# A change to a kernel

A Trainium2 kernel in raw Bass. Each change is traced through the code before it is run; then its result is given, and at the end why.

## The inputs

From the reference program:

~~~python
kernel_name = 'mk_gnn_preln_d4_gnn_r16_8eb32e'
~~~

The reference program's inputs, by name, type and shape:

~~~text
x: float32 [3125, 256]
src: int32 [103125]
dst: int32 [103125]
edge_type_64: int32 [103125]
edge_type_8: int32 [103125]
node_type_4: int32 [3125]
L0_gnn_k_linears: float32 [4, 256, 256]
L0_gnn_q_linears: float32 [4, 256, 256]
L0_gnn_v_linears: float32 [4, 256, 256]
L0_gnn_a_linears: float32 [4, 256, 256]
L0_gnn_relation_att: float32 [8, 4, 64, 64]
L0_gnn_relation_msg: float32 [8, 4, 64, 64]
L0_gnn_relation_pri: float32 [8, 4]
L0_gnn_skip: float32 [4]
L1_gnn_weight: float32 [256, 256]
L1_gnn_attn_l: float32 [4, 64]
L1_gnn_attn_r: float32 [4, 64]
L2_gnn_W_gc: float32 [256, 256]
L2_gnn_b_gc: float32 [256]
L2_gnn_W_res: float32 [256, 256]
L2_gnn_b_res: float32 [256]
L2_gnn_Wg: float32 [256, 64]
L2_gnn_bg: float32 [64]
L2_gnn_w1: float32 [64, 256, 512]
L2_gnn_b1: float32 [64, 512]
L2_gnn_w2: float32 [64, 512, 256]
L2_gnn_b2: float32 [64, 256]
L2_gnn_gamma: float32 [256]
L2_gnn_beta: float32 [256]
L3_gnn_query_emb: float32 [256]
L3_gnn_Wq: float32 [256, 256]
L3_gnn_bq: float32 [256]
L3_gnn_Wk: float32 [256, 256]
L3_gnn_bk: float32 [256]
L3_gnn_Wv: float32 [256, 256]
L3_gnn_bv: float32 [256]
L3_gnn_rel_w: float32 [64, 64]
L3_gnn_Wo: float32 [256, 256]
L3_gnn_bo: float32 [256]
L3_gnn_gamma: float32 [256]
L3_gnn_beta: float32 [256]
~~~

## The kernel

This version passes the check below. Parts that the changes do not touch are left out, as marked.

~~~python
import concourse.bass as bass
from concourse import mybir
from contextlib import ExitStack, contextmanager
F32, BF16, I32, U32 = mybir.dt.float32, mybir.dt.bfloat16, mybir.dt.int32, mybir.dt.uint32
ALU, ACT, AX = mybir.AluOpType, mybir.ActivationFunctionType, mybir.AxisListType
P = 128
N, E, D = 3125, 103125, 256
H, DK = 4, 64
NT, R8, R64 = 4, 8, 64
NB = -(-N // P)
NBP = NB + 1
NP = NBP * P
G = 4
SL = 6
EW = P * G
EP = E + EW
NI = -(-(E // EW + NB + 1) // 12) * 12
BI = 4
# ... lines 19 to 25 left out
HV = DK + 1
EX, HID, CAP = 64, 512, 1024
NTILE = N * 2 // P + EX
SLOTS = NTILE * P
# ... lines 30 to 55 left out
def rows(t, start, count=P):
    return t[bass.ds(start, count), :]
def at_least(eng, sem, count):
    if not isinstance(count, int) or count > 0:
# ... lines 60 to 64 left out
def run_ahead(eng, times, body):
    body(0, True)
    with eng.Fori(1, times - 1) as i:
        body(snap(eng, i + 0), True)
    body(times - 1, False)
def snap(eng, v):
    return v if isinstance(v, int) else eng.snap(v)
# ... lines 72 to 91 left out
def layer0_nodes(nc, A, T, K):
    with Stage(nc, "l0n") as S:
# ... lines 94 to 136 left out
        ra = S.sb("ra", [DK, 2, R8, 2, DK])
        rk = S.sb("rk", [P, 2, R8, DK])
        rv = S.sb("rv", [P, 2, R8, DK])
# ... lines 140 to 155 left out
        pB = [S.ps(f"pB{j}", [P, R8, DK]) for j in range(2)]
# ... lines 157 to 159 left out
        w_in, ra_in, rk_ps, rk_done = S.sem("w_in"), S.sem("ra_in"), S.sem("rk_ps"), S.sem("rk_done")
# ... lines 161 to 178 left out
        def _(sp):
# ... lines 180 to 190 left out
            for hh in range(2):
                for j in range(2):
                    sp.dma_start(ra[:, j, :, hh, :], A["L0_gnn_relation_att"][:, 2 * j + hh, :, :].rearrange("r d e -> d r e")).then_inc(ra_in, 16)
                    sp.dma_start(rv[hh * DK:(hh + 1) * DK, j, :, :],
                                 A["L0_gnn_relation_msg"][:, 2 * j + hh, :, :].rearrange("r d e -> d r e")).then_inc(ra_in, 16)
                    with nc.allow_non_contiguous_dma(reason="8 x 4 numbers"):
                        sp.dma_start(pri[hh * DK:(hh + 1) * DK, j, :],
                                     A["L0_gnn_relation_pri"][:, 2 * j + hh].rearrange("(o r) -> o r", o=1).to_broadcast([DK, R8])).then_inc(ra_in, 16)
            for w, a in ((wq, "q"), (wk, "k"), (wv, "v")):
                sp.dma_start(w[:, :, :, :].rearrange("p t c n -> p (t c) n"),
                             A[f"L0_gnn_{a}_linears"].rearrange("t (c p) n -> p (t c) n", p=P)).then_inc(w_in, 16)
# ... lines 202 to 205 left out
            def load(i):
                for u in range(2):
                    at_least(sp, x_used[u], i)
                    r = snap(sp, (2 * i + u) * P)
                    sp.dma_start(x[:, u, :], rows(T["x0"], r)).then_inc(x_in[u], 16)
                    sp.dma_start(mk[:, u, :], rows(T["tmask"], r)).then_inc(x_in[u], 16)
            def step(i, more):
                n = snap(sp, i + 1)
                if more:
                    load(n)
                for u in range(2):
                    r = snap(sp, (2 * i + u) * P)
# ... lines 218 to 220 left out
                    sp.dma_start(rows(T["q0"], r), q3[:, u, :, :].rearrange("p j n -> p (j n)")).then_inc(tab_out[u], 16)
                    sp.dma_start(rows(T["table0"].rearrange("(n r) c -> n (r c)", r=R8), r),
# ... lines 223 to 227 left out
            sp.dma_start(T["xslot"][0:SLOTS, :].rearrange("(b p) n -> p b n", p=P), zero[:, :].unsqueeze(1).to_broadcast([P, NTILE, D])).then_inc(stored, 16)
# ... lines 229 to 232 left out
            with sp.Fori(2, STEPS - 1) as i:
                step(snap(sp, i + 0), True)
# ... lines 235 to 240 left out
        def _(pool):
# ... lines 242 to 267 left out
            for i in range(NI):
                e0 = pool.value_load(K["items"][0:1, 0, i:i + 1], min_val=0, max_val=E)
                pool.dma_start(K["recs"][:, i, :, :].rearrange("p g c -> p (g c)"),
                               T["rec"][bass.ds(e0, EW), :].rearrange("(p g) c -> p (g c)", g=G)).then_inc(recs_in, 16)
            pool.wait_ge(recs_in, 16 * (NI + 1))
        @block.vector
        def _(dve):
# ... lines 275 to 291 left out
            def relations():
                dve.wait_ge(ra_in, 16 * 12)
                dve.tensor_scalar(pri[:, :, :], pri[:, :, :], DK ** -0.5, None, ALU.mult)
                dve.drain()
                for j in range(2):
                    dve.wait_ge(rk_ps, j + 1)
                    last = dve.tensor_tensor(rk[:, j, :, :], pB[j][:, :, :], pri[:, j, :].unsqueeze(2).to_broadcast([P, R8, DK]), ALU.mult)
# ... lines 299 to 376 left out
            def onehots(k):
                at_least(dve, oh_used, k)
                c0 = snap(dve, k * (HS * HG))
                for c in range(HS):
                    for out, w, v in ((ohl, P, lof), (ohh, NBP, hif)):
                        last = dve.tensor_tensor(out[c].rearrange("p (g k) -> p g k", g=HG), K["iota"][0:EC, 0:w].unsqueeze(1).to_broadcast([EC, HG, w]),
                                                 v[:, bass.ds(c0 + c * HG, HG)].unsqueeze(2).to_broadcast([EC, HG, w]), ALU.is_equal)
                last.then_inc(oh_built, 1)
            def masked(i):
                for u in range(2):
                    dve.wait_ge(x_in[u], snap(dve, (i + 1) * 32))
                    normalise(nc, dve, x[:, u, :], st[:, u, :], mv[:, u, :], h[:, u, :], var_ready[u], root_ready[u], snap(dve, i + 1))
# ... lines 389 to 393 left out
            def step(i, more):
                n = snap(dve, i + 1)
                if more:
                    masked(n)
                for u in range(2):
                    at_least(dve, tab_out[u], snap(dve, i * 32))
# ... lines 400 to 414 left out
            with dve.Fori(FIRST, STEPS - 1) as i:
                step(snap(dve, i + 0), True)
                onehots(snap(dve, i - (FIRST - 1)))
# ... lines 418 to 423 left out
        def _(pe):
            pe.wait_ge(consts, 1)
            pe.wait_ge(ra_in, 16 * 12)
            for j in range(2):
                for r in range(R8):
                    last = pe.transpose(pB[j][:, r, :], ra[:, j, r, :, :].rearrange("p a e -> p (a e)"), K["ident"][0:DK, 0:DK])
                last.then_inc(rk_ps, 1)
            pe.wait_ge(w_in, 48)
            pe.wait_ge(rk_done, 2)
            def turn_rows(i):
                for u in range(2):
                    pe.wait_ge(hm_ready[u], snap(pe, i + 1))
                    at_least(pe, hT_ready, snap(pe, 2 * i + u))
# ... lines 437 to 439 left out
            def step(i, more):
                n = snap(pe, i + 1)
                pe.wait_ge(hT_ready, snap(pe, 2 * i + 2))
# ... lines 443 to 454 left out
                for u in range(2):
                    for c in range(8):
                        k, j, hh = c // 4, c // 2 % 2, c % 2
                        at_least(pe, big_out, snap(pe, i * 16 + (u * 8 + c - 1)))
                        pe.matmul(pB[c % 2][:, :, :].rearrange("p r d -> p (r d)"), kv[hh * DK:(hh + 1) * DK, 2 * k + j, u, :],
                                  (rk, rv)[k][hh * DK:(hh + 1) * DK, j, :, :].rearrange("p r d -> p (r d)"), start=True, stop=True).then_inc(big_ps, 1)
# ... lines 461 to 472 left out
            def degrees(k):
                pe.wait_ge(oh_built, snap(pe, k + 1))
# ... lines 475 to 486 left out
            with pe.Fori(FIRST, STEPS - 1) as i:
                step(snap(pe, i + 0), True)
                degrees(snap(pe, i - FIRST))
# ... lines 490 to 493 left out
        def _(act):
            def roots(i):
                for u in range(2):
                    root(nc, act, mv[:, u, :], K["eps"], var_ready[u], root_ready[u], snap(act, i + 1))
            def turned(i):
                for u in range(2):
                    act.wait_ge(t_ps[u], snap(act, i + 1))
                    act.activation(hT[:, :, u, :], pT[:, :, :], ACT.Copy).then_inc(hT_ready, 1)
            def step(i, more):
                n = snap(act, i + 1)
# ... lines 504 to 508 left out
                act.activation(qs[:, :, :].rearrange("p u n -> p (u n)"), pQ[:, :], ACT.Copy)
                act.activation(kv[:, :, :, :], pKV[:, :, :, :], ACT.Copy).then_inc(kv_ready, 1)
                if more:
                    turned(n)
                for u in range(2):
                    at_least(act, tab_out[u], snap(act, i * 32))
                    for c in range(8):
                        k, hd = c // 4, c % 4
                        act.wait_ge(big_ps, snap(act, i * 16 + (u * 8 + c + 1)))
                        act.activation(tab[:, u, :, k, hd * DK:(hd + 1) * DK], pB[c % 2][:, :, :], ACT.Copy).then_inc(big_out, 1)
                    act.wait_ge(big_out, snap(act, i * 16 + (u * 8 + 8)))
# ... lines 520 to 528 left out
def attention_items(nc, name, table, ridx, q, agg, T, K, rel=None):
    with Stage(nc, name) as S:
        SK = 10
        VS = 3
        first = rel is None
# ... lines 534 to 549 left out
        fac = S.sb("fac", [P, 2, H, BI])
# ... lines 551 to 553 left out
        vw = S.sb("vw", [P, VS, G, H, HV])
        part = S.sb("part", [P, H, HV])
        acc = S.sb("acc", [P, BI, H, HV])
# ... lines 557 to 564 left out
        pR = pD[:, 0:G * DK].rearrange("p (g d) -> p g d", g=G)
# ... lines 566 to 570 left out
        sh_ps, z_ready, fac_ready, w_ready, ohf_ready = (S.sem(k) for k in ("sh_ps", "z_ready", "fac_ready", "w_ready", "ohf_ready"))
        vwa_ready, vwd_ready, a_ps, part_done, item_done = (S.sem(k) for k in ("vwa_ready", "vwd_ready", "a_ps", "part_done", "item_done"))
        key_done, ohrT_ready = S.sem("key_done"), S.sem("ohrT_ready")
        if first:
# ... lines 575 to 581 left out
        else:
            relw = S.sb("relw", [R64, 3, DK], BF16)
# ... lines 584 to 588 left out
        def live(m):
            return 0 <= m < NBT
        @block.sync
        def _(sp):
            if first:
# ... lines 594 to 602 left out
            def load_rows(m):
# ... lines 604 to 606 left out
                if not first:
# ... lines 608 to 610 left out
            def load_queries(n):
                b0 = sp.value_load(K["items"][0:1, 1, n:n + 1], min_val=0, max_val=NB * P)
                if n >= QS:
                    sp.wait_ge(qe_ps, n - QS + 1)
                sp.dma_start(qb[:, n % QS, :, :].rearrange("p j n -> p (j n)"), q[bass.ds(b0, P), :]).then_inc(q_in[n % QS], 16)
            def store(n):
                b0 = sp.value_load(K["items"][0:1, 1, n:n + 1], min_val=0, max_val=NB * P)
                ends = sp.value_load(K["items"][0:1, 5, n:n + 1], min_val=0, max_val=1)
                sp.wait_ge(item_done, n + 1)
                sp.dma_start(agg[bass.ds(b0, P), :], acc[:, n % BI, :, :].rearrange("p h c -> p (h c)"), cond=ends).then_inc(stored[n % BI], 16)
            load_rows(0)
            load_queries(0)
            if first:
                for h in range(H):
                    sp.dma_start(K["pen"][bass.ds(h, BI * G, H), :, 1:P + 1], T["drow"].rearrange("(m k) p -> k m p", k=BI * G)).then_inc(pen_in, 16)
# ... lines 626 to 636 left out
        def _(pool):
# ... lines 638 to 641 left out
            pool.memset(acc[:, BI - 1, :, :], 0.0)
            if first:
# ... lines 644 to 647 left out
            for n in range(NI):
# ... lines 649 to 651 left out
                for g in range(G):
                    pool.indirect_dma_start(kv[:, n % SK, g, :], None, table[:, :],
                                            bass.IndirectOffsetOnAxis(ap=K["recs"][:, n, g, ridx:ridx + 1], axis=0)).then_inc(kv_ready[n % SK], 16)
        @block.vector
        def _(dve):
            dve.wait_ge(consts, 1)
            if first:
# ... lines 659 to 676 left out
            def turned_onehots(m):
# ... lines 678 to 682 left out
                if not first:
                    dve.wait_ge(erow_in, 16 * (m + 1))
                    dve.tensor_scalar(ohrT[:, m % 2, :, :].rearrange("p k e -> p (k e)"), erow[:, :], K["pidx"][0:R64, 0:1], None, ALU.is_equal).then_inc(ohrT_ready, 1)
            def keys(n):
                dve.wait_ge(kv_ready[n % SK], 16 * G * (n // SK + 1))
                dve.wait_ge(qe_ps, n + 1)
                if not first:
                    key = kv[:, n % SK, :, 0:D].rearrange("p g (h d) -> p g h d", h=H)
                    dve.tensor_tensor(key, key, pR.unsqueeze(2).to_broadcast([P, G, H, DK]), ALU.add).then_inc(key_done, 1)
            def products(n):
                if not first:
# ... lines 694 to 699 left out
            def run_max(m):
                dve.wait_ge(s_ps, m + 1)
                if first and m == 0:
                    dve.wait_ge(pen_set, 1)
                dve.tensor_tensor_scan(run[:, :], K["pen"][:, m, 0:P], pS, 0.0, ALU.add, ALU.max).then_inc(run_done, 1)
            def run_ends(m):
                dve.wait_ge(run_done, m + 1)
                if m >= 1:
                    dve.wait_ge(fl_ps, m)
                dve.scalar_tensor_tensor(out=fl[:, :], in0=K["pen"][:, m, 1:P + 1], scalar=0.0, in1=run[:, :], op0=ALU.is_lt, op1=ALU.mult).then_inc(fl_ready, 1)
            def candidates(m):
                dve.wait_ge(m_ps, m + 1)
                dve.tensor_copy(cand[:, :, :, :], pM[:, :, :, 1, :])
                dve.drain()
                dve.tensor_tensor(cand[:, :, :, :], pM[:, :, :, 0, :], cand[:, :, :, :], ALU.subtract).then_inc(cand_done, 1)
                if m >= 1:
                    dve.tensor_copy(ch[:, :, 0], mxb[:, (m - 1) % 2, :, BI])
            def block_max(m):
                dve.wait_ge(cand_done, m + 1)
                dve.tensor_reduce(ch[:, :, 1:BI + 1].rearrange("p h i -> p i h"), cand[:, :, :, :].rearrange("p i g h -> p i h g"), AX.X, ALU.max).then_inc(ch_done, 1)
            def node_max(m):
                dve.wait_ge(ch_done, m + 1)
                dve.tensor_tensor_scan(mxb[:, m % 2, :, :].rearrange("p h i -> p (h i)"), K["pn"][:, m, :, :].rearrange("p h i -> p (h i)"),
                                       ch[:, :, :].rearrange("p h i -> p (h i)"), 0.0, ALU.add, ALU.max).then_inc(mx_ready, 1)
            def drop(m):
                dve.wait_ge(mx_ready, m + 1)
                dve.tensor_tensor(df[:, m % 2, :, :], mxb[:, m % 2, :, 0:BI], mxb[:, m % 2, :, 1:BI + 1], ALU.subtract).then_inc(d1_done, 1)
            def drop_new(m):
                dve.wait_ge(d1_done, m + 1)
                dve.scalar_tensor_tensor(out=df[:, m % 2, :, :], in0=K["pn"][:, m, :, 1:BI + 1], scalar=2.0, in1=df[:, m % 2, :, :], op0=ALU.mult, op1=ALU.add).then_inc(df_ready, 1)
            def shifted(m):
                dve.wait_ge(sh_ps, m + 1)
                if m >= 1:
                    dve.wait_ge(w_ready, m)
                dve.tensor_tensor(z[:, :], sc[:, m % 2, :], pSh.rearrange("p k h -> p (k h)"), ALU.subtract).then_inc(z_ready, 1)
            def weigh(n):
                m, j, v = n // BI, n % BI, n % VS
                dve.wait_ge(w_ready, m + 1)
                if n >= VS:
                    dve.wait_ge(a_ps, n - VS + 1)
                dve.tensor_copy(vw[:, v, :, :, DK], w[:, m % 2, j, :, :])
                dve.tensor_tensor(vw[:, v, AW:G, :, 0:DK], kv[:, n % SK, AW:G, D:2 * D].rearrange("p g (h d) -> p g h d", h=H),
                                  w[:, m % 2, j, AW:G, :].unsqueeze(3).to_broadcast([P, G - AW, H, DK]), ALU.mult).then_inc(vwd_ready, 1)
            def rescale(n):
                m, j = n // BI, n % BI
                dve.wait_ge(fac_ready, m + 1)
                if n:
                    dve.wait_ge(item_done, n)
                dve.tensor_tensor(part[:, :, :], acc[:, (n - 1) % BI, :, :], fac[:, m % 2, :, j].unsqueeze(2).to_broadcast([P, H, HV]), ALU.mult).then_inc(part_done, 1)
            def merge(n):
                dve.wait_ge(part_done, n + 1)
                dve.wait_ge(a_ps, n + 1)
                if n >= BI:
                    dve.wait_ge(stored[n % BI], 16 * (n // BI))
                dve.tensor_tensor(acc[:, n % BI, :, :], part[:, :, :], pA[n % 2][:, 0:H * HV].rearrange("p (h c) -> p h c", h=H), ALU.add).then_inc(item_done, 1)
            turned_onehots(0)
            for t in range(-BI, NI + BI):
                m, j = divmod(t, BI)
                n, r, x = t + BI, t - 3, t - 1
                if first and t == -2:
                    dve.wait_ge(pen_in, 16 * H)
                    dve.tensor_tensor(K["pen"][:, :, 1:P], K["pen"][:, :, 1:P], K["pen"][:, :, 2:P + 1], ALU.subtract).then_inc(pen_d, 1)
                    dve.wait_ge(pen_d, 1)
                    dve.tensor_scalar(K["pen"][:, :, 1:P], K["pen"][:, :, 1:P], 0.0, -BIG, ALU.is_lt, ALU.mult)
                    dve.memset(K["pen"][:, :, P:P + 1], -BIG)
                    dve.drain().then_inc(pen_set, 1)
                if live(m) and j == 1:
                    candidates(m)
                    block_max(m)
                if 0 <= r < NI:
                    rescale(r)
                if live(m) and j == 1:
                    node_max(m)
                if n < NI:
                    keys(n)
                    products(n)
                if live(m) and j == 0:
                    run_max(m)
                if live(m) and j == 1:
                    drop(m)
                if 0 <= r < NI:
                    merge(r)
                if live(m) and j == 0:
                    run_ends(m)
                if live(m) and j == 1:
                    shifted(m)
                    drop_new(m)
                if n < NI:
                    scores(n)
                if j == 2 and m + 2 < NBT:
                    turned_onehots(m + 2)
                if j == 3 and m + 1 < NBT:
                    onehots(m + 1)
                if 0 <= x < NI:
                    weigh(x)
        @block.tensor
        def _(pe):
            pe.wait_ge(consts, 1)
            if first:
                pe.wait_ge(rows_bf, 1)
                for c in range(8):
                    k = P if c < 7 else LAST
                    last = pe.transpose(pT[0][0:k, c, :], K["dlb"][:, :, :].rearrange("p i g -> p (i g)")[:, c * P:c * P + k], K["identb"][:, :])
                last.then_inc(rows_ps, 1)
                for c in range(8):
                    k = P if c < 7 else LAST
                    last = pe.transpose(pT[1][0:k, c, :], etb[:, c * P:c * P + k], K["identb"][:, :])
# ... lines 807 to 810 left out
            def queries(n):
# ... lines 812 to 819 left out
                if not first:
# ... lines 821 to 854 left out
            def sums(n):
# ... lines 856 to 858 left out
                if n >= 2:
                    pe.wait_ge(item_done, n - 1)
                for g in range(G):
                    last = pe.matmul(pA[n % 2][:, 0:H * HV], ohf[:, n % 2, g, :], vw[:, v, g, :, :].rearrange("p h c -> p (h c)"), start=(g == 0), stop=(g == G - 1))
                last.then_inc(a_ps, 1)
            queries(0)
            for t in range(-BI, NI + BI):
                m, j = divmod(t, BI)
                n = t + BI
                if live(m) and j == 0:
                    turn_scores(m)
                if live(m) and j == 1:
                    shift(m)
                if n + 1 < NI:
                    queries(n + 1)
                if live(m) and j == 0:
                    turn_ends(m)
                    spread(m)
                if 0 <= t - 2 < NI:
                    sums(t - 2)
        @block.scalar
        def _(act):
            if first:
                act.wait_ge(rows_ps, 1)
                act.activation(dT[:, 0, 0:7, :], pT[0][:, 0:7, :], ACT.Copy)
                act.activation(dT[0:LAST, 0, 7, :], pT[0][0:LAST, 7, :], ACT.Copy).then_inc(rows_T, 1)
                act.wait_ge(rows_ps, 2)
                act.activation(dT[:, 1, 0:7, :], pT[1][:, 0:7, :], ACT.Copy)
                act.activation(dT[0:LAST, 1, 7, :], pT[1][0:LAST, 7, :], ACT.Copy).then_inc(rows_T, 1)
            def widen(n):
                m, j = n // BI, n % BI
                act.wait_ge(oh_ready, m + 1)
                if n >= 2:
                    act.wait_ge(a_ps, n - 1)
                act.activation(ohf[:, n % 2, :, :], oh[:, m % 2, G * j:G * j + G, :], ACT.Copy).then_inc(ohf_ready, 1)
            def weigh(n, g0, g1):
                m, j, v = n // BI, n % BI, n % VS
                act.wait_ge(w_ready, m + 1)
                if n >= VS:
                    act.wait_ge(a_ps, n - VS + 1)
                for g in range(g0, g1):
                    for h in range(H):
                        last = act.activation(vw[:, v, g, h, 0:DK], kv[:, n % SK, g, D + h * DK:D + (h + 1) * DK], ACT.Copy, scale=w[:, m % 2, j, g, h:h + 1])
                if g1 == AW:
                    last.then_inc(vwa_ready, 1)
            def turned_ends(m):
                act.wait_ge(fl_ps, m + 1)
                if m >= 1:
                    act.wait_ge(m_ps, m)
                act.activation(flT[:, :, :, :].rearrange("p c k h -> p k c h"), pFL, ACT.Copy).then_inc(flT_ready, 1)
            def weights(m):
                act.wait_ge(df_ready, m + 1)
                if m >= 2:
                    act.wait_ge(part_done, BI * (m - 1))
                act.activation(fac[:, m % 2, :, :], df[:, m % 2, :, :], ACT.Exp).then_inc(fac_ready, 1)
                act.wait_ge(z_ready, m + 1)
                if m >= 2:
                    act.wait_ge(vwd_ready, BI * (m - 1))
                act.activation(w[:, m % 2, :, :, :].rearrange("p i g h -> p (i g h)"), z[:, :], ACT.Exp).then_inc(w_ready, 1)
            for t in range(0, NI + 1):
                m, j = divmod(t, BI)
                y = t - 1
                if live(m) and j == 1:
                    weights(m)
                if y >= 0:
                    widen(y)
                    weigh(y, 0, 1)
                if live(m) and j == 0:
                    turned_ends(m)
                if y >= 0:
                    weigh(y, 1, AW)
def layer12_nodes(nc, A, T, K, M):
    WX = D + 2 * H
    with Stage(nc, "l12n") as S:
        TB = 4
        AT = (0, 2, 8, 14, 20, NBP)
        GT = (0, 4, 8, 12, 16, 20, 24, NBP)
        NA, NG = len(AT) - 1, len(GT) - 1
        GW = 4
        wa = S.sb("wa", [P, 2, NT, D])
        wx = S.sb("wx", [P, 2, WX])
        att = S.sb("att", [P, 2, D])
        wtmp = S.sb("wtmp", [P, 2, 2, D])
        big = S.sb("big", [P, NBP, WX])
        rden = S.sb("rden", [P, NBP, H])
        aT = S.sb("aT", [P, 2, 2, P])
        hT = S.sb("hT", [P, 2, 2, P])
        tb = S.sb("tb", [P, TB, WX])
        st = S.sb("st", [P, NBP, 6])
        mv = S.sb("mv", [P, NBP, 4])
        si = S.sb("si", [P, NBP], I32)
        di = S.sb("di", [P, NBP], I32)
        gs = S.sb("gs", [P, NBP, H])
        z = S.sb("z", [P, NBP, H])
        al = S.sb("al", [P, NBP, H])
        sm = S.sb("sm", [P, NBP, 2])
        pr = S.sb("pr", [P, GW, H, DK])
        tm = S.sb("tm", [P, GW, DK])
        st2 = S.sb("st2", [P, NBP, 6])
        mv2 = S.sb("mv2", [P, NBP, 4])
        hs = S.sb("hs", [P, 2, GW, D])
        x, h, h2 = M["xx"], M["agg"][:, :, 0:D], M["h2"]
        ag = big[:, :, 0:H * HV].rearrange("p b (h c) -> p b h c", h=H)
        gd = big
        pT = S.ps("pT", [P, 4, P])
        pO = [S.ps(f"pO{u}", [P, NT, D]) for u in range(2)]
        pH = S.ps("pH", [P, 4, P])
# ... lines 966 to 978 left out
        def _(sp):
# ... lines 980 to 985 left out
            for t in range(NBP):
                sp.wait_ge(tb_ready, t + 1)
                sp.dma_start(rows(T["table1"], t * P), tb[:, t % TB, :]).then_inc(tb_out[t % TB], 16)
                sp.dma_start(rows(T["tablel"], t * P), tb[:, t % TB, D:D + H]).then_inc(tb_out[t % TB], 16)
# ... lines 990 to 998 left out
        def _(pool):
# ... lines 1000 to 1002 left out
            for t in range(NBP):
                j = t // GW
                pool.indirect_dma_start(gd[:, t, :], None, T["table1"][:, :], bass.IndirectOffsetOnAxis(ap=di[:, t:t + 1], axis=0)).then_inc(g_in[j], 16)
                pool.indirect_dma_start(gs[:, t, :], None, T["tablel"][:, :], bass.IndirectOffsetOnAxis(ap=si[:, t:t + 1], axis=0)).then_inc(g_in[j], 16)
        @block.vector
        def _(dve):
            def scale(j):
                a, b = AT[j], AT[j + 1]
                dve.wait_ge(ag_in[j], 16)
                dve.tensor_scalar(rden[:, a:b, :], ag[:, a:b, :, DK], 1e-30, None, ALU.max)
# ... lines 1013 to 1015 left out
                dve.tensor_tensor(h[:, a:b, :].rearrange("p b (h d) -> p b h d", h=H), ag[:, a:b, :, 0:DK],
                                  rden[:, a:b, :].unsqueeze(3).to_broadcast([P, b - a, H, DK]), ALU.mult).then_inc(scaled, 1)
# ... lines 1018 to 1046 left out
            scale(0)
            head_weights()
            for t in range(NBP + 2):
                for j in range(1, NA):
                    if t == max(AT[j] - 4, 1):
                        scale(j)
# ... lines 1053 to 1066 left out
            def heads_mean(j):
# ... lines 1068 to 1075 left out
                dve.tensor_tensor(pr[:, 0:b - a, :, :], gd[:, a:b, 0:D].rearrange("p b (h d) -> p b h d", h=H),
                                  al[:, a:b, :].unsqueeze(3).to_broadcast([P, b - a, H, DK]), ALU.mult)
# ... lines 1078 to 1081 left out
                dve.tensor_tensor(xs, xs, tm[:, 0:b - a, :].unsqueeze(2).to_broadcast([P, b - a, H, DK]), ALU.add).then_inc(x2_ready, 1)
# ... lines 1083 to 1150 left out
        def _(act):
# ... lines 1152 to 1154 left out
            with nc.allow_non_contiguous_dma(reason="the ends of the first 3328 edges, once"):
                for t, a in ((si, "src"), (di, "dst")):
                    act.dma_start(t[:, :], A[a][0:NP].rearrange("(b p) -> p b", p=P)).then_inc(edges_in, 16)
            def turned(t):
# ... lines 1159 to 1161 left out
                act.activation(aT[:, t % 2, :, :], pT[:, 0:2, :], ACT.Copy).then_inc(aT_ready, 1)
# ... lines 1163 to 1170 left out
            def projected(t):
# ... lines 1172 to 1174 left out
                act.activation(tb[:, t % TB, :], pX[t % 2][:, 0:WX], ACT.Copy).then_inc(tb_ready, 1)
# ... lines 1176 to 1184 left out
            def positive(j):
# ... lines 1186 to 1188 left out
                for t in range(a, b):
                    act.wait_ge(n_ready, t + 1)
                    last = act.activation(hs[:, j % 2, t - a, :], h[:, t, :], ACT.Relu, scale=K["rdego"][:, t:t + 1])
# ... lines 1192 to 1203 left out
def sum_items(nc, name, table, A, T, K, M):
    with Stage(nc, name) as S:
        W = D + 1
# ... lines 1207 to 1210 left out
        acc = S.sb("acc", [P, SL, W])
# ... lines 1212 to 1214 left out
        row_ready, oh_ready, a_ps, item_done, filed = (many(k) for k in ("row_ready", "oh_ready", "a_ps", "item_done", "filed"))
# ... lines 1216 to 1220 left out
        def _(pool):
            pool.memset(row[:, :, :, D:W], 1.0)
            pool.memset(acc[:, SL - 1, :], 0.0)
            pool.drain().then_inc(consts, 1)
            pool.wait_ge(idx_ready, 1)
            for i in range(NI):
# ... lines 1227 to 1229 left out
                for g in range(G):
                    pool.indirect_dma_start(row[:, s, g, 0:D], None, table[:, :],
                                            bass.IndirectOffsetOnAxis(ap=idx[:, i, g:g + 1], axis=0)).then_inc(row_ready[s], 16)
        @block.vector
        def _(dve):
# ... lines 1235 to 1244 left out
            def add(i):
                s, n = turn(i)
                before = (s - 1) % SL
                if i:
                    dve.wait_ge(item_done[before], (i - 1) // SL + 1)
# ... lines 1250 to 1252 left out
                dve.scalar_tensor_tensor(out=acc[:, s, :], in0=acc[:, before, :], scalar=K["itf"][:, i, 1:2], in1=pA[s % 2][:, 0:W],
                                         op0=ALU.mult, op1=ALU.add).then_inc(item_done[s], 1)
# ... lines 1255 to 1262 left out
        def _(pe):
            pe.wait_ge(consts, 1)
            for i in range(NI):
# ... lines 1266 to 1268 left out
                if i >= 2:
                    pe.wait_ge(item_done[(i - 2) % SL], (i - 2) // SL + 1)
# ... lines 1271 to 1274 left out
        def _(act):
            for i in range(NI):
                s, n = turn(i)
                b = act.value_load(K["items"][0:1, 2, i:i + 1], min_val=0, max_val=NB)
                act.wait_ge(item_done[s], n + 1)
                if i:
                    act.wait_ge(filed[(s - 1) % SL], (i - 1) // SL + 1)
                last = act.activation(all_agg[:, bass.ds(b, 1), :].rearrange("p b c -> p (b c)"), acc[:, s, :], ACT.Copy)
                last.then_inc(filed[s], 1)
        @block.sync
        def _(sp):
# ... lines 1286 to 1290 left out
            sp.dma_start(M["bg"][:, :], A["L2_gnn_bg"].rearrange("(o n) -> o n", o=1).to_broadcast([P, EX])).then_inc(next_in, 16)
            sp.wait_ge(next_in, 16 * 6)
def route(nc, A, T, K, M):
    with Stage(nc, "gate") as S:
# ... lines 1295 to 1299 left out
        lg = S.sb("lg", [P, NBP, EX])
        v8 = S.sb("v8", [P, NBP, 8])
        i8 = S.sb("i8", [P, NBP, 8], U32)
        live = S.sb("live", [P, NBP])
# ... lines 1304 to 1307 left out
        oh = S.sb("oh", [P, 2, EX, NBP], BF16)
        picked = S.sb("picked", [P, EX, NBP])
        again = S.sb("again", [P, EX, NBP])
        upto = S.sb("upto", [P, EX, NBP], BF16)
        before = S.sb("before", [P, P], BF16)
        ones = S.sb("ones", [P, P], BF16)
        ps = S.sb("ps", [P, EX, NBP])
        pr = S.sb("pr", [P, 2, EX, NBP])
# ... lines 1316 to 1323 left out
        cc = S.sb("cc", [EX, 1])
        s8 = S.sb("s8", [EX, CAP // P])
        nt = S.sb("nt", [EX, 1])
        ts = S.sb("ts", [EX, 2])
        dg = S.sb("dg", [EX, EX])
        ji = S.sb("ji", [EX, NTILE], I32)
        jf = S.sb("jf", [EX, NTILE])
        s8i = S.sb("s8i", [EX, CAP // P], I32)
        sr = S.sb("sr", [P, EX])
        tf = S.sb("tf", [1, 2, NTILE])
        EB = EX // 4
# ... lines 1335 to 1347 left out
        def _(pool):
# ... lines 1349 to 1351 left out
            pool.iota(ji[:, :], pattern=[[1, NTILE]], base=0, channel_multiplier=0)
# ... lines 1353 to 1358 left out
            for t in range(NBP):
                for k in range(2):
                    pool.indirect_dma_start(T["xslot"][:, :], bass.IndirectOffsetOnAxis(ap=to[:, t, k:k + 1], axis=0), xx[:, t, :], None).then_inc(sent, 16)
            pool.wait_ge(sent, 16 * 2 * NBP)
        @block.vector
        def _(dve):
            dve.tensor_scalar(rd[:, :], agg[:, :, D], 1.0, None, ALU.max).then_inc(clipped, 1)
            dve.tensor_tensor(bias[:, 0, :], bias[:, 0, :], bias[:, 1, :], ALU.add)
            dve.tensor_reduce(live[:, :], K["mask"][:, :, 0, :], AX.X, ALU.add)
# ... lines 1368 to 1378 left out
            def logits(t):
                dve.wait_ge(l_ps, t + 1)
                dve.tensor_tensor(lg[:, t, :], pL[t % 2][:, 0:EX], bg[:, :], ALU.add).then_inc(lg_ready, 1)
# ... lines 1382 to 1399 left out
            alive = live[:, :].unsqueeze(2).to_broadcast([P, NBP, 2])
# ... lines 1401 to 1404 left out
            for k in range(2):
                last = dve.tensor_tensor(oh[:, k, :, :], K["iota"][:, 0:EX].unsqueeze(2).to_broadcast([P, EX, NBP]),
                                         ef[:, :, k].unsqueeze(1).to_broadcast([P, EX, NBP]), ALU.is_equal)
# ... lines 1408 to 1418 left out
            dve.tensor_scalar(cc[:, :], pCount[0:EX, 0:1], float(CAP), None, ALU.min)
# ... lines 1420 to 1423 left out
            dve.tensor_copy(ts[:, 0:1], pFirst[0:EX, 0:1])
            dve.drain()
            dve.tensor_tensor(ts[:, 1:2], ts[:, 0:1], nt[:, :], ALU.add)
            dve.tensor_scalar(dg[:, :], K["ident"][0:EX, 0:EX], ts[:, 0:1], float(FAR), ALU.mult, ALU.mult)
# ... lines 1428 to 1431 left out
            dve.tensor_copy(sr[:, :], pBase[:, 0:EX])
            dve.tensor_scalar(tf[:, 0, :], pTiles[0:1, 0:NTILE], float(EX - 1), None, ALU.min)
            dve.tensor_scalar(tf[:, 1, :], pTiles[0:1, 0:NTILE], float(EX), None, ALU.is_lt)
            dve.drain()
            dve.tensor_copy(K["tiles"][:, :, :], tf[:, :, :])
# ... lines 1437 to 1442 left out
            dve.tensor_tensor(pr[:, :, :, :], oh[:, :, :, :], ps[:, :, :].unsqueeze(1).to_broadcast([P, 2, EX, NBP]), ALU.mult)
# ... lines 1444 to 1477 left out
        def _(act):
            act.wait_ge(clipped, 1)
            act.activation(rd[:, :], rd[:, :], ACT.Sqrt).then_inc(rooted, 1)
            def turned(t):
# ... lines 1482 to 1484 left out
                act.activation(mT[:, t % 2, :, :].rearrange("p c k -> p (c k)"), pT[t % 2][:, :], ACT.Copy).then_inc(mT_ready, 1)
            def turned_xx(t):
# ... lines 1487 to 1489 left out
                act.activation(xT[:, t % 2, :, :].rearrange("p c k -> p (c k)"), pT2[t % 2][:, 0:2 * P], ACT.Copy).then_inc(xT_ready, 1)
# ... lines 1491 to 1498 left out
        def _(pe):
# ... lines 1500 to 1521 left out
            def logits(t):
                pe.wait_ge(xT_ready, t + 1)
                if t >= 2:
                    pe.wait_ge(lg_ready, t - 1)
                for c in range(2):
                    last = pe.matmul(pL[t % 2][:, 0:EX], xT[:, t % 2, c, :], wg[:, c, :], start=(c == 0), stop=(c == 1))
                last.then_inc(l_ps, 1)
            for t in range(NBP + 3):
                if t < NBP:
                    turn(t)
                if 0 <= t - 1 < NBP:
                    residual(t - 1)
                if 0 <= t - 2 < NBP:
                    turn_xx(t - 2)
                if 0 <= t - 3 < NBP:
                    logits(t - 3)
            pe.wait_ge(bf_ready, 1)
            pe.wait_ge(consts, 1)
            pe.wait_ge(upto_ready, 1)
            pe.matmul(pCount[0:EX, 0:1], upto[:, :, NBP - 1], ones[:, 0:1], start=True, stop=True).then_inc(count_ps, 1)
            flat = lambda a: a.rearrange("p e t -> p (e t)")
            pe.wait_ge(lg_ready, NBP)
            for b in range(4):
                out = wide[:, b, 0:EB * NBP]
                e = slice(b * EB, (b + 1) * EB)
                pe.matmul(out, before[:, :], flat(oh[:, 0, e, :]), start=True, stop=False)
                pe.matmul(out, before[:, :], flat(oh[:, 1, e, :]), start=False, stop=False)
                last = pe.matmul(out, ones[:, :], flat(upto[:, e, :]), start=False, stop=True)
            last.then_inc(rank_ps, 1)
            pe.wait_ge(nt_ready, 1)
            pe.matmul(pFirst[0:EX, 0:1], K["upper"][0:EX, 0:EX], nt[:, :], start=True, stop=True).then_inc(first_ps, 1)
            pe.wait_ge(dg_ready, 1)
            pe.matmul(pBase[:, 0:EX], K["ones"][0:EX, :], dg[:, :], start=True, stop=True)
            pe.matmul(pTiles[0:1, 0:NTILE], K["ones"][0:EX, 0:1], jf[:, :], start=True, stop=True).then_inc(base_ps, 1)
def experts(nc, A, T, K):
    with Stage(nc, "exp") as S:
        HC = HID // P
        U = 8
        w1 = S.sb("w1", [P, U, 2, HID])
        w2 = S.sb("w2", [P, U, HC, D])
        b1 = S.sb("b1", [HC, U, P])
        b2 = S.sb("b2", [P, U, D])
        x = S.sb("x", [P, U, D])
        xT = S.sb("xT", [P, U, 2, P])
        b1T = S.sb("b1T", [P, U, HC])
        h1 = S.sb("h1", [P, U, HC, P])
        y = S.sb("y", [P, U, D])
        zero = S.sb("zero", [P, D])
        pX = [S.ps(f"pX{u}", [P, 4, P]) for u in range(2)]
        pH = [S.ps(f"pH{u}", [P, HC, P]) for u in range(2)]
        pY = [S.ps(f"pY{u}", [P, 512]) for u in range(2)]
        w_in, stored = S.sems_of("w_in", U), S.sems_of("stored", U)
        x_ps, xT_ready, h_ps, h_ready, y_ps, y_ready = (S.sem(k) for k in ("x_ps", "xT_ready", "h_ps", "h_ready", "y_ps", "y_ready"))
        turn, zeroed, dump = S.sem("turn"), S.sem("zeroed"), S.sem("dump")
        block = S.block()
        def need(eng, sem, i, u):
            at_least(eng, sem, snap(eng, i * U + (u + 1)))
        @block.sync
        def _(sp):
            sp.wait_ge(zeroed, 1)
            sp.dma_start(T["yslot"][SLOTS:SLOTS + P, :], zero[:, :]).then_inc(dump, 16)
            def load(i, u):
                e = sp.value_load(K["tiles"][0:1, 0, bass.ds(i * U + u, 1)], min_val=0, max_val=EX - 1)
                live = sp.value_load(K["tiles"][0:1, 1, bass.ds(i * U + u, 1)], min_val=0, max_val=1)
                need(sp, y_ready, i - 1, u)
                sp.sem_inc(turn, 1)
                sp.dma_start(w1[:, u, :, :], A["L2_gnn_w1"][bass.ds(e, 1), :, :].rearrange("e (p c) n -> p (e c) n", c=2), cond=live).then_inc(w_in[u], 16)
                sp.dma_start(w2[:, u, :, :], A["L2_gnn_w2"][bass.ds(e, 1), :, :].rearrange("e (c p) n -> p (e c) n", p=P), cond=live).then_inc(w_in[u], 16)
                sp.dma_start(x[:, u, :], rows(T["xslot"], snap(sp, (i * U + u) * P)), cond=live).then_inc(w_in[u], 16)
                sp.dma_start(b1[:, u, :], A["L2_gnn_b1"][bass.ds(e, 1), :].rearrange("e (m p) -> (e m) p", p=P)).then_inc(w_in[u], 16)
                sp.dma_start(b2[:, u, :], A["L2_gnn_b2"][bass.ds(e, 1), :].to_broadcast([P, D]), cond=live).then_inc(w_in[u], 16)
            for u in range(U):
                load(0, u)
            def step(i):
                for u in range(U):
                    r = snap(sp, (i * U + u) * P)
                    need(sp, y_ready, i, u)
                    sp.sem_inc(turn, 1)
                    sp.dma_start(rows(T["yslot"], r), y[:, u, :]).then_inc(stored[u], 16)
                    if not (isinstance(i, int) and i == NTILE // U - 1):
                        load(i + 1, u)
            step(0)
            with sp.Fori(1, NTILE // U - 1) as i:
                step(i)
            step(NTILE // U - 1)
            sp.wait_ge(dump, 16)
            for u in range(U):
                sp.wait_ge(stored[u], 16 * (NTILE // U))
        @block.gpsimd
        def _(pool):
            pool.memset(zero[:, :], 0.0).then_inc(zeroed, 1)
        @block.tensor
        def _(pe):
            def turn_rows(i, u):
                pe.wait_ge(w_in[u], snap(pe, (i + 1) * 80))
                need(pe, xT_ready, *((i, u - 2) if u >= 2 else (i - 1, u + U - 2)))
                for c in range(2):
                    pe.transpose(pX[u % 2][:, c, :], x[:, u, bass.ds(c, P, 2)], K["ident"][:, :])
                pe.transpose(pX[u % 2][:, 2, 0:HC], b1[:, u, :], K["ident"][0:HC, 0:HC]).then_inc(x_ps, 1)
            def hidden(i, u):
                need(pe, xT_ready, i, u)
                need(pe, h_ready, *((i, u - 2) if u >= 2 else (i - 1, u + U - 2)))
                for m in range(HC):
                    for c in range(2):
                        last = pe.matmul(pH[u % 2][:, m, :], w1[:, u, c, m * P:(m + 1) * P], xT[:, u, c, :], start=(c == 0), stop=(c == 1))
                last.then_inc(h_ps, 1)
            def result(i, u):
                need(pe, h_ready, i, u)
                need(pe, y_ready, *((i, u - 2) if u >= 2 else (i - 1, u + U - 2)))
                for m in range(HC):
                    last = pe.matmul(pY[u % 2][:, 0:D], h1[:, u, m, :], w2[:, u, m, :], start=(m == 0), stop=(m == HC - 1))
                last.then_inc(y_ps, 1)
# ... lines 1634 to 1642 left out
            repeat(pe, NTILE // U, step)
        @block.scalar
        def _(act):
# ... lines 1646 to 1653 left out
            repeat(act, NTILE // U, step)
        @block.vector
        def _(dve):
# ... lines 1657 to 1661 left out
            def result(i, u):
                at_least(dve, stored[u], snap(dve, i * 16))
                need(dve, y_ps, i, u)
                dve.tensor_tensor(y[:, u, :], pY[u % 2][:, 0:D], b2[:, u, :], ALU.add).then_inc(y_ready, 1)
# ... lines 1666 to 1673 left out
            repeat(dve, NTILE // U, step)
def combine(nc, A, T, K, M):
    with Stage(nc, "comb") as S:
        U = 4
# ... lines 1678 to 1692 left out
        x2_in, c_in, va_ready, xm_ready, part_done, y_done, m_ps, d_ready, sq_ready, v_ps, v_ready, s_ready, scaled, next_in = (
            S.sem(k) for k in ("x2_in", "c_in", "va_ready", "xm_ready", "part_done", "y_done", "m_ps", "d_ready", "sq_ready", "v_ps", "v_ready",
# ... lines 1695 to 1712 left out
        def _(pool):
            for t in range(NBP):
                if t >= U:
                    pool.wait_ge(y_done, t - U + 1)
                for k in range(2):
                    pool.indirect_dma_start(ya[:, t % U, k, :], None, T["yslot"][:, :], bass.IndirectOffsetOnAxis(ap=K["slot"][:, t, k:k + 1], axis=0)).then_inc(y_in[t % U], 16)
        @block.vector
        def _(dve):
            dve.wait_ge(c_in, 32)
            dve.tensor_reduce(va[:, :], K["mask"][:, :, 0, :], AX.X, ALU.add).then_inc(va_ready, 1)
            def first(t):
# ... lines 1724 to 1727 left out
                dve.scalar_tensor_tensor(out=tmp[:, t % 2, :], in0=ya[:, t % U, 0, :], scalar=K["share"][:, t, 0:1], in1=xx[:, t, :],
                                         op0=ALU.mult, op1=ALU.add).then_inc(part_done, 1)
            def second(t):
                dve.wait_ge(part_done, t + 1)
                dve.scalar_tensor_tensor(out=Y[:, t, :], in0=ya[:, t % U, 1, :], scalar=K["share"][:, t, 1:2], in1=tmp[:, t % 2, :],
                                         op0=ALU.mult, op1=ALU.add).then_inc(y_done, 1)
            for t in range(NBP):
                first(t)
# ... lines 1736 to 1757 left out
            def scale(j):
                dve.tensor_tensor(quarter(SQ, j), quarter(Y, j), over(sd[:, :], j), ALU.mult).then_inc(scaled, 1)
            scale(0)
            for j in range(4):
                if j < 3:
                    scale(j + 1)
# ... lines 1764 to 1777 left out
        def _(act):
            act.wait_ge(va_ready, 1)
            for t in range(NBP):
                act.activation(xx[:, t, :], xx[:, t, :], ACT.Copy, scale=va[:, t:t + 1]).then_inc(xm_ready, 1)
# ... lines 1782 to 1786 left out
def layer3_nodes(nc, A, T, K, M):
    with Stage(nc, "l3n") as S:
# ... lines 1789 to 1796 left out
        relr = S.sb("relr", [R64, DK])
        rel3 = S.sb("rel3", [R64, 3, DK], BF16)
# ... lines 1799 to 1820 left out
        def _(sp):
# ... lines 1822 to 1824 left out
            for t in range(NBP):
                sp.wait_ge(kv_ready, t + 1)
                sp.dma_start(rows(T["table3"], t * P), kv[:, t % R, :, :].rearrange("p k n -> p (k n)")).then_inc(kv_out[t % R], 16)
                sp.wait_ge(q_split, t + 1)
                sp.dma_start(rows(T["q3"], t * P), q3[:, t % R, :, :].rearrange("p j n -> p (j n)")).then_inc(q_out[t % R], 16)
# ... lines 1830 to 1859 left out
        def _(dve):
# ... lines 1861 to 1880 left out
            def split(t):
# ... lines 1882 to 1884 left out
                dve.scalar_tensor_tensor(out=qr[:, t % 2, :], in0=pQ[t % 2][:, 0:D], scalar=DK ** -0.5, in1=q3[:, t % R, 0, :], op0=ALU.mult, op1=ALU.subtract)
# ... lines 1886 to 1932 left out
        def _(act):
# ... lines 1934 to 1937 left out
            def turned(t):
# ... lines 1939 to 1941 left out
                act.activation(eT[:, t % 2, :, :], pE[t % 2][:, 0:2, :], ACT.Copy).then_inc(eT_ready, 1)
# ... lines 1943 to 1945 left out
            def stored(t):
# ... lines 1947 to 1950 left out
                act.activation(q3[:, t % R, 0, :], pQ[t % 2][:, 0:D], ACT.Copy, scale=DK ** -0.5).then_inc(first_ready, 1)
                act.activation(kv[:, t % R, :, :].rearrange("p k n -> p (k n)"), pK[t % 2][:, :], ACT.Copy).then_inc(kv_ready, 1)
# ... lines 1953 to 1963 left out
def output(nc, A, T, K, out):
    with Stage(nc, "fin") as S:
# ... lines 1966 to 1983 left out
        w_in, gb_in = S.sem("w_in"), S.sem("gb_in")
# ... lines 1985 to 2006 left out
        def _(pool):
            pool.wait_ge(gb_in, 32)
            for j, (c0, c1) in enumerate(zip(CT, CT[1:])):
                pool.wait_ge(v_in[j], 16)
                pool.wait_ge(none_ready, j + 1)
                pool.tensor_tensor(heads(v[:, c0:c1, :]), heads(v[:, c0:c1, :]), none[:, c0:c1, :].unsqueeze(3).to_broadcast([P, c1 - c0, H, DK]), ALU.mult).then_inc(v_masked, 1)
# ... lines 2013 to 2015 left out
        def _(dve):
            def emptied(j):
                c0, c1 = CT[j], CT[j + 1]
                dve.wait_ge(ag_in[j], 16)
                dve.tensor_scalar(none[:, c0:c1, :], ag[:, c0:c1, :, DK], 0.0, None, ALU.is_equal).then_inc(none_ready, 1)
                dve.tensor_scalar(rd[:, c0:c1, :], ag[:, c0:c1, :, DK], 1e-30, None, ALU.max)
# ... lines 2022 to 2024 left out
                dve.tensor_tensor(heads(a[:, c0:c1, :]), ag[:, c0:c1, :, 0:DK], rd[:, c0:c1, :].unsqueeze(3).to_broadcast([P, c1 - c0, H, DK]), ALU.mult)
# ... lines 2026 to 2069 left out
        def _(pe):
# ... lines 2071 to 2087 left out
            pe.wait_ge(w_in, 32)
# ... lines 2089 to 2095 left out
        def _(act):
            act.dma_start(w[:, :, :], A["L3_gnn_Wo"].rearrange("(c p) n -> p c n", p=P)).then_inc(w_in, 16)
            act.dma_start(bo[:, :], A["L3_gnn_bo"].rearrange("(o n) -> o n", o=1)).then_inc(w_in, 16)
# ... lines 2099 to 2104 left out
            for j in range(NC):
                for t in range(CT[j], CT[j + 1]):
# ... lines 2107 to 2109 left out
                    act.activation(aT[:, t % 2, :, :], pA[t % 2][:, 0:2, :], ACT.Copy).then_inc(aT_ready, 1)
                rooted(j)
SCRATCH = {"x0": ([NP, D], F32), "rec": ([EP, 4], I32), "tmask": ([NP, 2 * NT], F32), "itemf": ([NI, 4], F32),
# ... lines 2113 to 2115 left out
           "xslot": ([SLOTS + 2 * NBP * P, D], F32), "yslot": ([SLOTS + P, D], F32), "x3": ([NP, D], F32), "h3": ([NP, D], F32),
           "q3": ([NP, 3 * D], BF16), "table3": ([NP, 2 * D], F32), "rel": ([R64, 3 * DK], BF16), "drow": ([NI * G, P], BF16), "erow": ([NI * G, P], BF16), "agg3": ([NP, H * HV], F32)}
DEBUG = False
def build(nc, A, out):
    ctx = ExitStack()
    with ctx:
        T = {k: nc.dram_tensor(f"t_{k}", s, d, **({"kind": "ExternalOutput"} if DEBUG else {})).ap() for k, (s, d) in SCRATCH.items()}
        sb = lambda name, shape, dt=F32: ctx.enter_context(nc.sbuf_tensor(f"k_{name}", shape, dt))
        K = {"ident": sb("ident", [P, P]), "ones": sb("ones", [P, P]), "upper": sb("upper", [P, P]), "iota": sb("iota", [P, P]),
# ... lines 2125 to 2130 left out
             "slot": sb("slot", [P, NBP, 2], I32), "share": sb("share", [P, NBP, 2]), "tiles": sb("tiles", [1, 2, NTILE], I32)}
# ... lines 2132 to 2134 left out
        with ExitStack() as held:
            on = lambda name, shape: held.enter_context(nc.sbuf_tensor(f"moe_{name}", shape, F32))
            M = {"xx": on("xx", [P, NBP, D])}
            with ExitStack() as front:
                on = lambda name, shape: front.enter_context(nc.sbuf_tensor(f"moe_{name}", shape, F32))
                M |= {"agg": on("agg", [P, NBP, D + 1]), "h2": on("h2", [P, NBP, D]), "w": on("w", [P, 4, D]),
                      "wg": on("wg", [P, 2, EX]), "bias": on("bias", [P, 2, D]), "bg": on("bg", [P, EX])}
# ... lines 2142 to 2146 left out
            M |= {"x3": on("x3", [P, NBP, D]), "w3": on("w3", [P, 2, 3, D]), "b3": on("b3", [3, 3, D]), "qe": on("qe", [P, D]), "rel": on("rel", [R64, DK])}
# ... lines 2148 to 2166 left out
~~~

## The check

Each version is built for the chip and then run in the instruction-level simulator with its race detector on. The run must end, and the outputs must be finite and agree with the reference within bounds. A version can fail by a data race, a semaphore race, a deadlock, NaN or inf, wrong values, a read of memory that it has not written, or a refusal by the build. The simulator fills memory that was never written with NaN and refuses most reads of bytes that still belong to an earlier tile.

## Change 1, to the kernel above

~~~diff
--- before.py
+++ after.py
@@ -737,7 +737,8 @@
                 dve.wait_ge(w_ready, m + 1)
                 if n >= VS:
                     dve.wait_ge(a_ps, n - VS + 1)
-                dve.tensor_copy(vw[:, v, :, :, DK], w[:, m % 2, j, :, :])
+                if first:
+                    dve.tensor_copy(vw[:, v, :, :, DK], w[:, m % 2, j, :, :])
                 dve.tensor_tensor(vw[:, v, AW:G, :, 0:DK], kv[:, n % SK, AW:G, D:2 * D].rearrange("p g (h d) -> p g h d", h=H),
                                   w[:, m % 2, j, AW:G, :].unsqueeze(3).to_broadcast([P, G - AW, H, DK]), ALU.mult).then_inc(vwd_ready, 1)
             def rescale(n):
@@ -766,7 +767,7 @@
                 if live(m) and j == 1:
                     candidates(m)
                     block_max(m)
-                if 0 <= r < NI:
+                if first and 0 <= r < NI:
                     rescale(r)
                 if live(m) and j == 1:
                     node_max(m)
@@ -896,6 +897,8 @@
                 act.wait_ge(w_ready, m + 1)
                 if n >= VS:
                     act.wait_ge(a_ps, n - VS + 1)
+                if not first and g0 == 0:
+                    act.activation(vw[:, v, :, :, DK], w[:, m % 2, j, :, :], ACT.Copy)
                 for g in range(g0, g1):
                     for h in range(H):
                         last = act.activation(vw[:, v, g, h, 0:DK], kv[:, n % SK, g, D + h * DK:D + (h + 1) * DK], ACT.Copy, scale=w[:, m % 2, j, g, h:h + 1])
@@ -915,17 +918,27 @@
                 if m >= 2:
                     act.wait_ge(vwd_ready, BI * (m - 1))
                 act.activation(w[:, m % 2, :, :, :].rearrange("p i g h -> p (i g h)"), z[:, :], ACT.Exp).then_inc(w_ready, 1)
-            for t in range(0, NI + 1):
+            def rescale(n):
+                m, j = n // BI, n % BI
+                act.wait_ge(fac_ready, m + 1)
+                if n:
+                    act.wait_ge(item_done, n)
+                for h in range(H):
+                    last = act.activation(part[:, h, :], acc[:, (n - 1) % BI, h, :], ACT.Copy, scale=fac[:, m % 2, h, j:j + 1])
+                last.then_inc(part_done, 1)
+            for t in range(0, NI + (1 if first else 3)):
                 m, j = divmod(t, BI)
-                y = t - 1
+                y, r = t - 1, t - 3
                 if live(m) and j == 1:
                     weights(m)
-                if y >= 0:
+                if not first and 0 <= r < NI:
+                    rescale(r)
+                if 0 <= y < NI:
                     widen(y)
                     weigh(y, 0, 1)
                 if live(m) and j == 0:
                     turned_ends(m)
-                if y >= 0:
+                if 0 <= y < NI:
                     weigh(y, 1, AW)
 def layer12_nodes(nc, A, T, K, M):
     WX = D + 2 * H
~~~

### Trace

1. The diff, hunk by hunk.
 - DVE `weigh`: the copy of `w` into `vw[:, v, :, :, DK]` now runs only if `first`.
 - DVE loop: `rescale(r)` now runs only if `first`. It wrote `part`, read `acc` and `fac`, and incremented `part_done`.
 - ACT `weigh`: if not `first` and `g0 == 0`, an activation copies `w[:, m % 2, j]` into `vw[:, v, :, :, DK]`.
 - ACT gains `rescale(n)`: four activations `part[:, h, :] = acc * fac`, the last one incrementing `part_done`.
 - ACT loop: the range ends at NI + 3 if not `first`. `rescale(t - 3)` is placed after `weights(m)` and before `widen`. The guards on `y` become `0 <= y < NI`.

2. Sizes. E // EW = 103125 // 512 = 201 and NB = 25, so 201 + 25 + 1 = 227, and NI rounds up to 228. BI = 4. The line defining NBT is left out, but `live(m)` must cover blocks 0 and 1, since `weigh(n)` for n = 4 to 7 waits `w_ready` 2. For `first` true, the ACT range, the `y` guards and the DVE path reduce to the old behaviour (t from 0 to 228, y from 0 to 227). Only the call with `rel` given changes. The calls in `build` are left out; `layer3_nodes` prepares `rel3` and a `table3` for such a call.

3. The moved ones-column copy. Is `w` ready, and is the slot of `vw` free? ACT `weigh` has `act.wait_ge(w_ready, m + 1)` and, from n = 3, `act.wait_ge(a_ps, n - VS + 1)` before the new line. `vwa_ready` is incremented by the last activation of the second call, later on the same queue. The Trainium skill calls ACT strict FIFO, so the column is covered by that increment as much as the g = 0 activations are. Rewriting `w` at m >= 2 waits `vwd_ready`, while the new reader is ACT itself, whose reads of `w` for block m - 2 are covered by its own `a_ps` waits in `widen`. Bytes of column DK and columns 0:DK are disjoint. No fault appears here. The operands are [P, G, H] on both sides, in SBUF, which ACT may read and write.

4. Operands of the ACT `rescale`. `acc[:, (n-1) % BI, h, :]` is [P, 65], `part[:, h, :]` is [P, 65], and `fac[:, m % 2, h, j:j + 1]` is [P, 1], a legal per-partition scale. `fac` is [P, 2, H, BI], so the index order is right, and the value equals the old product `fac[:, m % 2, :, j]` broadcast over HV.

5. Hazards on `part` and `acc`. For n = 0, `acc[:, 3]` is read, written by `pool.memset(acc[:, BI - 1, :, :], 0.0)`. ACT does not wait on `consts` in the printed lines, but `fac_ready` 1 follows `df_ready` 1, which DVE gives after `dve.wait_ge(consts, 1)`. For n >= 1, `act.wait_ge(item_done, n)` follows `merge(n-1)`, which both wrote `acc[(n-1) % 4]` and read `part`. `merge(n+3)`, which overwrites slot (n-1) % 4, comes after `part_done` n + 4. The data are ordered.

6. `fac` reuse: `weights(m)` waits `part_done` BI*(m-1). At m = 2, t = 9, that is 4. ACT has issued `rescale(5)` at t = 8, so six increments are due. That self-wait can be met.

7. Now the order of waits between ACT and DVE, since `part_done` has changed its producer. First block, t = 0 to 4.
 - t = 1: DVE has r = -2, so no merge. It runs candidates, block_max, node_max, drop(0), `shifted(0)` and `drop_new(0)`. ACT `weights(0)` waits `df_ready` 1 and `z_ready` 1, and both arrive.
 - t = 3: ACT `rescale(0)` needs `fac_ready` 1 only and gives `part_done` 1. DVE `merge(0)` waits `part_done` 1 and `a_ps` 1 (PE `sums(0)` at t = 2, after ACT `weigh(0)` at t = 1), then gives `item_done` 1.
 - t = 4: DVE has r = 1. ACT `rescale(1)` waits `item_done` 1 and gives `part_done` 2. DVE `merge(1)` gives `item_done` 2, then `run_ends(1)`. ACT continues with `widen(3)`, `weigh(3, 0, 1)`, `turned_ends(1)`, `weigh(3, 1, AW)`. At n = 3 these wait `a_ps` 1 for the `vw` slot and `a_ps` 2 for `ohf`. PE `sums(1)` at its t = 3 needs items already weighed. All of these can be met.

8. t = 5, where m = 1, j = 1 and r = 2. DVE order in the loop: `candidates(1)`, `block_max(1)`, no rescale, `node_max(1)`, `keys(9)`, `products(9)`, `drop(1)`, `merge(2)`, then `shifted(1)`, `drop_new(1)`. `merge(2)` begins with `dve.wait_ge(part_done, n + 1)`, that is 3. So far 2 increments exist. Who gives the third? ACT `rescale(2)`, at its t - 3 = 2, so also t = 5.

9. ACT order at t = 5: `weights(1)` first, then `rescale(2)`. `weights(1)` begins with `act.wait_ge(df_ready, m + 1)`, that is 2. The only increment of `df_ready` is in `drop_new`, and the second one is `drop_new(1)`, which DVE issues after `merge(2)`. Is there another way out? `df_ready` stands at 1 from `drop_new(0)`. ACT cannot reach `rescale(2)` without passing `weights(1)`, because a queue does not skip a waiting instruction. DVE cannot reach `drop_new(1)` without passing `merge(2)`. The cycle is: DVE `merge(2)` waits on ACT `rescale(2)`, behind ACT `weights(1)`, which waits on DVE `drop_new(1)`, behind `merge(2)`.

10. Why the earlier version escapes: DVE `rescale(2)` ran at t = 5 before `merge(2)` and needed only `fac_ready` 1 and `item_done` 2. It did not lie behind `weights(1)`. Block 0 escaped in the changed version only because r was negative at t = 1. The clash recurs at every t = 4m + 1 for m >= 1.

11. Remaining places. The ACT tail, t = 229 and 230, supplies `rescale(226)` and `rescale(227)`, and `rescale(225)` falls at t = 228, so the count of 228 matches `merge(227)` waiting `part_done` 228. `part_done` has a single producer in each call, so no two increments compete for a wait.

12. Weighing. Data ordering, operand shapes and the total count hold. The wait cycle at t = 5 does not depend on timing and is certain in the call with `rel`. No unordered access was found before it. The forecast is a hang with ACT at `df_ready` >= 2 and DVE at `part_done` >= 3.

Verdict before the run: it deadlocks (chance of passing: 2 in 100).

### Result

The version deadlocked.

~~~text
DeadlockException: Deadlock detected!
simulate(): machine quiescent with 31 timeline(s) still parked — deadlock:
  core 0 I-53407: parked on SemWait { wait: SyncWait { sync_type: semaphore, id: 150, ant_name: Some("l3e_ohrT_ready"), wait_mode: sem_ge_imm, wait_value: Some(4), wait_reg: None }, receive_overhead_ns: 0 }
  core 0 I-63885: parked on SemWait { wait: SyncWait { sync_type: semaphore, id: 144, ant_name: Some("l3e_vwa_ready"), wait_mode: sem_ge_imm, wait_value: Some(5), wait_reg: None }, receive_overhead_ns: 8 }
  core 0 I-67017: parked on SemWait { wait: SyncWait { sync_type: semaphore, id: 147, ant_name: Some("l3e_part_done"), wait_mode: sem_ge_imm, wait_value: Some(3), wait_reg: None }, receive_overhead_ns: 11 }
  core 0 I-72216: parked on SemWait { wait: SyncWait { sync_type: semaphore, id: 149, ant_name: Some("l3e_key_done"), wait_mode: sem_ge_imm, wait_value: Some(11), wait_reg: None }, receive_overhead_ns: 29 }
  core 0 I-82630: p
~~~

## Trying a fix

Step 9 found this cycle. The line parked on `l3e_part_done` with value 3 is DVE `merge(2)`; its missing increment is ACT `rescale(2)`, queued behind `weights(1)`. The printed message is cut, so ACT's own wait is not shown. The repair puts `rescale(r)` ahead of `weights(m)`.

~~~diff
--- before.py
+++ after.py
@@ -930,8 +930,8 @@
                 m, j = divmod(t, BI)
                 y, r = t - 1, t - 3
+                if not first and 0 <= r < NI:
+                    rescale(r)
                 if live(m) and j == 1:
                     weights(m)
-                if not first and 0 <= r < NI:
-                    rescale(r)
                 if 0 <= y < NI:
                     widen(y)
~~~

At t = 4m + 1, `rescale(4m - 2)` belongs to block m - 1, so it needs only `fac_ready` m and the merge of DVE's previous step. Its increment then frees `merge` and `drop_new(m)`. Reuse of `df` stays ordered, since earlier merges wait on rescales that waited for `fac_ready`. The risk left is a second wait cycle or race through left-out lines of PE; every printed wait points to earlier work. Chance of passing: 90 in 100.

The patched version passed the check.

The run confirms the cause and the order of the two ScalarE calls; the patched version was not run on a chip. The patch cures the fault and keeps the whole change. The order it sets was needed already, since `df_ready` m + 1 comes after that `merge`. "every printed wait points to earlier work" is too wide if it means earlier trips: `weights(m)` waits on `drop_new(m)` of the same trip. VectorE's `shifted` and `drop_new` before `merge` could also serve, untested.

## Why change 1 failed

ScalarE and VectorE each take their instructions through an in-order queue, so one that waits holds back all behind it; the Trainium skill's PSUM page calls these queues strict FIFO. Before the change `rescale` stood on VectorE ahead of `merge`, outside the queue that holds `weights`. In the patch the same protection comes from its place ahead of `weights` on ScalarE. A chip would hang too (not run).

The trace in hindsight. The forecast before the run was right, and steps 8 and 9 decided it.

Step 6 (six increments due before `weights(2)`) counts correctly but is never reached in the failing version, since ScalarE stops at t = 5. In the patched version `rescale(6)` also stands ahead of `weights(2)`, so seven are due and the wait for four can be met.

The first result agrees with step 2 that block 1 is live in the `rel` call. The pass of the patched version bears out, in the simulator, the data order that steps 3 to 6 found for the moved copy and for the ScalarE `rescale`, beyond t = 5 as well.

To carry over. When a step of a software-pipelined loop moves to another engine, write out both engines' order within one trip and check that the moved producer does not stand behind a wait whose source comes after its consumer. Take the first trip where the moved producer and the wait ahead of it both occur, since the first block can hide the cycle.
